# First full version: linear cross-attention plus top-2 mixture-of-experts block, hand-synchronised across five engines with hi/lo float32r projections

A Trainium2 kernel in raw Bass, reviewed for correctness before it was run.

## The reference

~~~python
import numpy as np
import jax
import jax.numpy as jnp
def _softmax(x, axis=-1):
    return jax.nn.softmax(x, axis=axis)
def _gelu(x):
    return jax.nn.gelu(x, approximate=True)
def _silu(x):
    return jax.nn.silu(x)
def _sigmoid(x):
    return jax.nn.sigmoid(x)
def _layernorm(x, axis=-1, eps=1e-05):
    m = jnp.mean(x, axis=axis, keepdims=True)
    v = jnp.var(x, axis=axis, keepdims=True)
    return (x - m) / jnp.sqrt(v + eps)
def _scatter_add(tgt, idx, src, axis=0):
    return tgt.at[idx].add(src)
def _segment_sum(src, seg, n):
    return jax.ops.segment_sum(src, seg, n)
kernel_name = 'mk_xattn_ffn_d1_seqx_r4_b990bf'
def setup_inputs(seed: int=0):
    np.random.seed(seed)
    _w = jnp.asarray
    def _rec_inputs():
        import jax
        import jax.numpy as jnp
        _rk = jax.random.key(seed)
        x = -0.000125 + 0.9999 * jax.random.normal(jax.random.fold_in(_rk, 1), (4, 512, 512), jnp.float32)
        _lenS = 512 - jax.random.randint(jax.random.fold_in(_rk, 7), (4,), 0, max(1, 512 // 4) + 1, jnp.int32)
        _lenS2 = 1024 - jax.random.randint(jax.random.fold_in(_rk, 8), (4,), 0, max(1, 1024 // 4) + 1, jnp.int32)
        _ctx_2048P = jax.random.normal(jax.random.fold_in(_rk, 11), (4, 16, 512), jnp.float32)
        _ctx_2048c = jax.random.dirichlet(jax.random.fold_in(_rk, 511), 0.3 * jnp.ones((16,), jnp.float32), (4, 1024))
        _ctx_2048t = jnp.einsum('bsk,bkd->bsd', _ctx_2048c, _ctx_2048P)
        _ctx_2048t = _ctx_2048t * jax.lax.rsqrt(jnp.mean(jnp.square(_ctx_2048t)) + 1e-12) * 0.953939
        ctx_2048 = -1.52775e-05 + 0.999936 * (_ctx_2048t + 0.3 * jax.random.normal(jax.random.fold_in(_rk, 611), (4, 1024, 512), jnp.float32))
        return (x, ctx_2048)
    x, ctx_2048 = _rec_inputs()
    def _L0_xattn_setup():
        import jax, jax.numpy as jnp
        import numpy as np
        EPS = 1e-06
        NUM_HEADS = 16
        def _feature_map(x):
            return jnp.where(x > 0, x + 1.0, jnp.exp(x))
        key = jax.random.key(seed)
        ks = jax.random.split(key, 7)
        B, L, S, D = (4, 1024, 1024, 512)
        sc = 1.0 / np.sqrt(D)
        return {'query': jax.random.normal(ks[0], (B, L, D), jnp.float32), 'kv': jax.random.normal(ks[1], (B, S, D), jnp.float32), 'Wq': jax.random.normal(ks[2], (D, D), jnp.float32) * sc, 'Wg': jax.random.normal(ks[3], (D, D), jnp.float32) * sc, 'bg': jnp.ones((D,), jnp.float32), 'Wkv': jax.random.normal(ks[4], (2 * D, D), jnp.float32) * sc, 'Wo': jax.random.normal(ks[5], (D, D), jnp.float32) * sc}
    _L0_xattn_all = _L0_xattn_setup()
    _L0_xattn_in = {k: v for k, v in _L0_xattn_all.items() if k in ('Wq', 'Wg', 'bg', 'Wkv', 'Wo')}
    del _L0_xattn_all
    def _L0_ffn_setup():
        import jax, jax.numpy as jnp
        import numpy as np
        K_TOP = 2
        key = jax.random.key(seed)
        k0, k1, k2 = jax.random.split(key, 3)
        B, S, D, E, F = (4, 512, 512, 8, 512)
        x = jax.random.normal(k0, (B, S, D), dtype=jnp.float32)
        Wr = jax.random.normal(k1, (D, E), dtype=jnp.float32) * 0.02
        We = jax.random.normal(k2, (E, D, F), dtype=jnp.float32) * 0.02
        be = jnp.zeros((E, F), dtype=jnp.float32)
        return {'x': x, 'Wr': Wr, 'We': We, 'be': be}
    _L0_ffn_all = _L0_ffn_setup()
    _L0_ffn_in = {k: v for k, v in _L0_ffn_all.items() if k in ('Wr', 'We', 'be')}
    del _L0_ffn_all
    return {'x': x, 'ctx_2048': ctx_2048, 'L0_xattn_Wq': _L0_xattn_in['Wq'], 'L0_xattn_Wg': _L0_xattn_in['Wg'], 'L0_xattn_bg': _L0_xattn_in['bg'], 'L0_xattn_Wkv': _L0_xattn_in['Wkv'], 'L0_xattn_Wo': _L0_xattn_in['Wo'], 'L0_ffn_Wr': _L0_ffn_in['Wr'], 'L0_ffn_We': _L0_ffn_in['We'], 'L0_ffn_be': _L0_ffn_in['be']}
def reference(x, ctx_2048, L0_xattn_Wq, L0_xattn_Wg, L0_xattn_bg, L0_xattn_Wkv, L0_xattn_Wo, L0_ffn_Wr, L0_ffn_We, L0_ffn_be):
    import jax
    import jax.numpy as jnp
    def _L0_xattn_ref(query, kv, Wq, Wg, bg, Wkv, Wo):
        import jax, jax.numpy as jnp
        import numpy as np
        EPS = 1e-06
        NUM_HEADS = 16
        def _feature_map(x):
            return jnp.where(x > 0, x + 1.0, jnp.exp(x))
        B, L, D = query.shape
        S = kv.shape[1]
        H = NUM_HEADS
        hd = D // H
        q = query @ Wq.T
        gate = jax.nn.sigmoid(query @ Wg.T + bg)
        kvp = kv @ Wkv.T
        k, v = jnp.split(kvp, 2, axis=-1)
        q = _feature_map(q.reshape(B, L, H, hd).transpose(0, 2, 1, 3))
        k = _feature_map(k.reshape(B, S, H, hd).transpose(0, 2, 1, 3))
        v = v.reshape(B, S, H, hd).transpose(0, 2, 1, 3)
        kv_summary = jnp.einsum('bhsd,bhse->bhde', k, v)
        k_sum = k.sum(axis=-2)
        z = 1.0 / (jnp.einsum('bhld,bhd->bhl', q, k_sum)[..., None] + EPS)
        attn = jnp.einsum('bhld,bhde->bhle', q, kv_summary) * z
        attn = attn.transpose(0, 2, 1, 3).reshape(B, L, D)
        out = attn * gate @ Wo.T
        return out
    def _L0_ffn_ref(x, Wr, We, be):
        import jax, jax.numpy as jnp
        import numpy as np
        K_TOP = 2
        logits = jnp.einsum('bsd,de->bse', x, Wr)
        w, sel = jax.lax.top_k(logits, K_TOP)
        w = jax.nn.softmax(w, axis=-1)
        E = We.shape[0]
        gate = jnp.einsum('bsk,bske->bse', w, jax.nn.one_hot(sel, E, dtype=w.dtype))
        out = jnp.zeros(x.shape[:2] + (We.shape[2],), dtype=x.dtype)
        for e in range(E):
            out = out + gate[..., e:e + 1] * (jnp.einsum('bsd,df->bsf', x, We[e]) + be[e])
        return out
    x = x + _L0_xattn_ref(_layernorm(x, axis=-1), ctx_2048, L0_xattn_Wq, L0_xattn_Wg, L0_xattn_bg, L0_xattn_Wkv, L0_xattn_Wo)
    x = x + _L0_ffn_ref(_layernorm(x, axis=-1), L0_ffn_Wr, L0_ffn_We, L0_ffn_be)
    return x
_drawn_inputs = setup_inputs
def setup_inputs(seed=0):
    import zlib
    import numpy as np
    out = dict(_drawn_inputs(seed))
    spreads = {'L0_xattn_bg': (1.0, 0.2), 'L0_ffn_be': (0.0, 0.1)}
    factors = {}
    for name, (base, spread) in spreads.items():
        noise = np.random.default_rng([zlib.crc32(name.encode()), seed]).standard_normal(out[name].shape)
        drawn = base * np.exp(spread * noise) if base else spread * noise
        out[name] = jnp.asarray(drawn.astype(out[name].dtype))
    for name, factor in factors.items():
        out[name] = (out[name] * factor).astype(out[name].dtype)
    return out
~~~

## The kernel

A first version; none has passed the check yet.

The kernel computes layernorm, gated linear cross-attention with a residual, then layernorm and a top-2-of-8 expert layer with a residual, one batch per loop trip. Large projections run as three float32r products of high and low halves, while the router, the experts and the attention sums stay in fp32. Weights are transposed and split once. After that, every engine runs its own four-trip loop, ordered by counting semaphores whose thresholds are affine in the trip number. Two transpose banks, four rotating projection banks and two summary banks fill PSUM.

~~~python
from contextlib import ExitStack
import concourse.bass as bass
from concourse import mybir
F32 = mybir.dt.float32
F32R = mybir.dt.float32r
U32 = mybir.dt.uint32
ALU = mybir.AluOpType
ACT = mybir.ActivationFunctionType
P = 128
HEADS = 16
ATTN_EPS = 1e-6
NORM_EPS = 1e-5
def xattn_moe_kernel(nc, x, ctx_in, wq, wg, bg, wkv, wo, wr, we, be, out):
    B, L, D = x.shape
    S = ctx_in.shape[1]
    E = we.shape[0]
    KT = D // P
    ST = S // P
    TT = L // P
    G = D // P
    HG = HEADS // G
    HD = D // HEADS
    CW = P + HG
    assert L == D == 512 and S % (2 * P) == 0 and E == 8
    with ExitStack() as stack:
        def sb(name, shape, dt=F32):
            return stack.enter_context(nc.sbuf_tensor(name, shape, dt))
        def sem(name):
            return stack.enter_context(nc.semaphore(name))
        wraw = sb("wraw", [P, 2, 4, D])
        w_hi = sb("w_hi", [P, 5, KT, D], F32R)
        w_lo = sb("w_lo", [P, 5, KT, D], F32R)
        WK, WV, WQ, WG, WO = range(5)
        wr_sb = sb("wr_sb", [P, KT, E])
        bias_raw = sb("bias_raw", [64, D])
        bias = sb("bias", [64, D], F32R)
        pick = sb("pick", [64, 1 + E, P], F32R)
        ident = sb("ident", [P, P])
        mask = sb("mask", [P, CW])
        iota8 = sb("iota8", [P, E])
        mhalf = sb("mhalf", [P, TT])
        ctx_raw = sb("ctx_raw", [P, 2, 2, D])
        ctxT_hi = sb("ctxT_hi", [P, 2, KT, P], F32R)
        ctxT_lo = sb("ctxT_lo", [P, 2, KT, P], F32R)
        expk = sb("expk", [P, 2, D])
        khat = sb("khat", [P, 2, D])
        vones = sb("vones", [P, 2, G, CW])
        kvbd = sb("kvbd", [P, G, CW])
        x_raw = sb("x_raw", [P, TT, D])
        xn = sb("xn", [P, 2, D])
        xT_hi = sb("xT_hi", [P, KT, L], F32R)
        xT_lo = sb("xT_lo", [P, KT, L], F32R)
        expq = expk
        qhat = sb("qhat", [P, G, L])
        gate = sb("gate", [P, TT, D])
        pick_raw = gate[0:64, :, :].rearrange("p t d -> p (t d)")[:, 0:(1 + E) * P].rearrange("p (n c) -> p n c", n=1 + E)
        num = sb("num", [P, 2, D])
        ag = sb("ag", [P, 2, D])
        agT_hi = sb("agT_hi", [P, 2, KT, P], F32R)
        agT_lo = sb("agT_lo", [P, 2, KT, P], F32R)
        x2 = sb("x2", [P, TT, D])
        x2n = xn
        x2T = qhat[:, :, :].rearrange("p t (k c) -> p t k c", k=KT)
        stats = sb("stats", [P, 6])
        mv = sb("mv", [P, 2, TT, 2])
        rstd = sb("rstd", [P, 2, TT])
        den = sb("den", [P, 2, HEADS])
        z = sb("z", [P, 2, HEADS])
        route = sb("route", [P, 64])
        routei = sb("routei", [P, 8], U32)
        egate = sb("egate", [P, TT, E])
        tp = [stack.enter_context(nc.psum_tensor(f"tp{i}", [P, KT, P], F32)) for i in range(2)]
        pj = [stack.enter_context(nc.psum_tensor(f"pj{i}", [P, D], F32)) for i in range(4)]
        kvp = [stack.enter_context(nc.psum_tensor(f"kvp{i}", [P, 2, CW], F32)) for i in range(2)]
        w_loaded = [sem(f"w_loaded{i}") for i in range(2)]
        small_loaded = sem("small_loaded")
        x_loaded = sem("x_loaded")
        ctx_loaded = [sem(f"ctx_loaded{i}") for i in range(2)]
        we_loaded = [sem(f"we_loaded{i}") for i in range(2)]
        stored = sem("stored")
        consts = sem("consts")
        turned, hi_done, lo_done = sem("turned"), sem("hi_done"), sem("lo_done")
        k_done, v_done, kv_done = sem("k_done"), sem("v_done"), sem("kv_done")
        q_done, g_done, at_done = sem("q_done"), sem("g_done"), sem("at_done")
        wo_done, logit_done, moe_done = sem("wo_done"), sem("logit_done"), sem("moe_done")
        expk_done, mink_done, khat_done, v_copied = sem("expk_done"), sem("mink_done"), sem("khat_done"), sem("v_copied")
        kvbd_done = sem("kvbd_done")
        expq_done, minq_done, qhat_done, gate_done = sem("expq_done"), sem("minq_done"), sem("qhat_done"), sem("gate_done")
        mean_done, xn_done = sem("mean_done"), sem("xn_done")
        num_done, ag_done = sem("num_done"), sem("ag_done")
        x2_done, mean2_done, x2n_done = sem("x2_done"), sem("mean2_done"), sem("x2n_done")
        logit_copied, gap_done, gap_exp = sem("logit_copied"), sem("gap_done"), sem("gap_exp")
        egate_done = sem("egate_done")
        acc_done = sem("acc_done")
        dve_step, pool_step = sem("dve_step"), sem("pool_step")
        UNITS = ST + 3 * TT
        PER = {
            "turned": UNITS, "hi": UNITS, "lo": UNITS, "k": ST, "v": ST, "kv": 1, "q": G, "g": TT,
            "at": TT, "wo": TT, "logit": TT, "moe": E * TT, "expk": ST, "mink": ST, "khat": ST,
            "v_copied": ST, "kvbd": 1, "expq": G, "minq": G, "qhat": G, "gate": TT, "mean": 1, "xn": TT,
            "num": TT, "ag": TT, "x2": TT, "mean2": TT, "x2n": TT, "logit_copied": TT, "gap": TT,
            "gap_exp": TT, "egate": TT, "acc": E * TT,
        }
        SEMS = {
            "turned": turned, "hi": hi_done, "lo": lo_done, "k": k_done, "v": v_done, "kv": kv_done,
            "q": q_done, "g": g_done, "at": at_done, "wo": wo_done, "logit": logit_done, "moe": moe_done,
            "expk": expk_done, "mink": mink_done, "khat": khat_done, "v_copied": v_copied,
            "kvbd": kvbd_done, "expq": expq_done, "minq": minq_done, "qhat": qhat_done,
            "gate": gate_done, "mean": mean_done, "xn": xn_done, "num": num_done, "ag": ag_done,
            "x2": x2_done, "mean2": mean2_done, "x2n": x2n_done, "logit_copied": logit_copied,
            "gap": gap_done, "gap_exp": gap_exp, "egate": egate_done, "acc": acc_done,
        }
        def nth(name, b, i):
            return (b + 1) * PER[name] + i + 1
        USES = []
        for i in range(ST):
            USES += [("khat", i), ("v_copied", i)]
        USES += [("qhat", g) for g in range(G)]
        USES += [("gate", t) for t in range(TT)]
        for t in range(TT):
            USES += [("num", t), ("num", t)]
        USES += [("x2", t) for t in range(TT)]
        USES += [("logit_copied", t) for t in range(TT)]
        USES += [("acc", i) for i in range(E * TT)]
        assert len(USES) % 4 == 0
        FIRST_Q, FIRST_G = 2 * ST, 2 * ST + G
        FIRST_AT = FIRST_G + TT
        FIRST_WO = FIRST_AT + 2 * TT
        FIRST_LOGIT = FIRST_WO + TT
        FIRST_MOE = FIRST_LOGIT + TT
        X0, AG0, Z0 = ST, ST + TT, ST + 2 * TT
        block = stack.enter_context(nc.Block())
        @block.sync
        def _(sp):
            srcs = [wkv[0:D, :], wkv[D:2 * D, :], wq, wg, wo]
            for n, src in enumerate(srcs):
                if n >= 2:
                    sp.wait_ge(lo_done, KT * (n - 1))
                sp.dma_start(wraw[:, n % 2, :, :], src.rearrange("(a p) d -> p a d", p=P)).then_inc(w_loaded[n % 2], 16)
                if n == 0:
                    sp.dma_start(wr_sb[:, :, :], wr.rearrange("(k p) e -> p k e", p=P)).then_inc(small_loaded, 16)
                    sp.wait_ge(consts, 1)
                    for row in (0, 32):
                        sp.dma_start(bias_raw[row:row + 1, :], bg.rearrange("(a d) -> a d", a=1)).then_inc(small_loaded, 16)
                        sp.dma_start(bias_raw[row + 1:row + 1 + E, :], be).then_inc(small_loaded, 16)
            sp.wait_ge(lo_done, 5 * KT)
            with sp.Fori(0, B) as b:
                sp.wait_ge(x2_done, nth("x2", b, -1))
                sp.dma_start(x_raw[:, :, :], x[b, :, :].rearrange("(t p) d -> p t d", p=P)).then_inc(x_loaded, 16)
                for j in range(ST // 2):
                    sp.wait_ge(lo_done, nth("lo", b, 2 * j - 3) if j >= 2 else nth("lo", b, -1))
                    sp.dma_start(ctx_raw[:, j % 2, :, :],
                                 ctx_in[b, 2 * j * P:(2 * j + 2) * P, :].rearrange("(t p) d -> p t d", p=P)).then_inc(ctx_loaded[j % 2], 16)
                for e in range(E):
                    sp.wait_ge(moe_done, nth("moe", b, (e - 1) * TT - 1))
                    sp.dma_start(wraw[:, e % 2, :, :], we[e, :, :].rearrange("(k p) f -> p k f", p=P)).then_inc(we_loaded[e % 2], 16)
                for t in range(TT):
                    sp.wait_ge(acc_done, nth("acc", b, (E - 1) * TT + t))
                    sp.dma_start(out[b, t * P:(t + 1) * P, :], x2[:, t, :]).then_inc(stored, 16)
            sp.wait_ge(stored, 16 * B * TT)
        @block.gpsimd
        def _(pool):
            for name in ("mink", "minq", "xn", "x2n", "ag"):
                pool.sem_inc(SEMS[name], PER[name])
            nc.gpsimd.memset(bias_raw[:, :], 0.0).then_inc(consts, 1)
            nc.gpsimd.memset(ident[:, :], 0.0).then_inc(pool_step, 1)
            nc.gpsimd.memset(mask[:, :], 1.0).then_inc(pool_step, 1)
            nc.gpsimd.memset(pick_raw[:, :, :], 0.0).then_inc(pool_step, 1)
            nc.gpsimd.memset(mhalf[:, :], -0.5).then_inc(pool_step, 1)
            nc.gpsimd.memset(vones[:, :, :, P:CW], 1.0).then_inc(consts, 1)
            nc.gpsimd.iota(iota8[:, :], pattern=[[1, E]], base=0, channel_multiplier=0,
                           allow_small_or_imprecise_dtypes=True).then_inc(consts, 1)
            pool.wait_ge(pool_step, 4)
            for row in (0, 32):
                nc.gpsimd.affine_select(out=pick_raw[:, :, :], in_=pick_raw[:, :, :], compare_op=ALU.not_equal, fill=1.0,
                                        base=-row, pattern=[[-1, 1 + E], [0, P]], channel_multiplier=1).then_inc(pool_step, 1)
                pool.wait_ge(pool_step, 5 + row // 32)
            nc.gpsimd.tensor_copy(pick[:, :, :], pick_raw[:, :, :]).then_inc(consts, 1)
            nc.gpsimd.affine_select(out=ident[:, :], in_=ident[:, :], compare_op=ALU.not_equal, fill=1.0,
                                    base=0, pattern=[[-1, P]], channel_multiplier=1).then_inc(consts, 1)
            m4 = mask[:, 0:P].rearrange("p (h e) -> p h e", h=HG)
            for n, (ap, pat) in enumerate(((m4, [[-HD, HG], [0, HD]]), (mask[:, P:CW], [[-HD, HG]]))):
                nc.gpsimd.affine_select(out=ap, in_=ap, compare_op=ALU.is_ge, fill=0.0, base=0,
                                        pattern=pat, channel_multiplier=1).then_inc(pool_step, 1)
                pool.wait_ge(pool_step, 7 + 2 * n)
                nc.gpsimd.affine_select(out=ap, in_=ap, compare_op=ALU.is_ge, fill=0.0, base=HD - 1,
                                        pattern=[[-s, c] for s, c in pat], channel_multiplier=-1).then_inc(pool_step, 1)
                pool.wait_ge(pool_step, 8 + 2 * n)
            nc.gpsimd.memset(rstd[:, :, :], 0.0).then_inc(consts, 1)
            STEPS = 2 + 2 * TT
            base = 10
            with pool.Fori(0, B) as b:
                def rsqrt(slot, t0, nt, k):
                    nc.gpsimd.tensor_scalar(rstd[:, slot, t0:t0 + nt], mv[:, slot, t0:t0 + nt, 1], NORM_EPS, None,
                                            ALU.add).then_inc(pool_step, 1)
                    pool.wait_ge(pool_step, b * STEPS + base + k + 1)
                    nc.gpsimd.tensor_tensor(rstd[:, slot, t0:t0 + nt], rstd[:, slot, t0:t0 + nt], mhalf[:, 0:nt],
                                            ALU.pow).then_inc(pool_step, 1)
                    pool.wait_ge(pool_step, b * STEPS + base + k + 2)
                def min_k(i):
                    pool.wait_ge(expk_done, nth("expk", b, i))
                    nc.gpsimd.tensor_scalar(expk[:, i % 2, :], expk[:, i % 2, :], 1.0, None, ALU.min).then_inc(mink_done, 1)
                def norm_x(t):
                    pool.wait_ge(turned, nth("turned", b, X0 + t - 2 if t >= 2 else -1))
                    nc.gpsimd.tensor_scalar(xn[:, t % 2, :], x_raw[:, t, :], mv[:, 0, t, 0:1], rstd[:, 0, t:t + 1],
                                            ALU.subtract, ALU.mult).then_inc(xn_done, 1)
                for i in range(ST):
                    min_k(i)
                    if i == 3:
                        pool.wait_ge(mean_done, nth("mean", b, 0))
                        rsqrt(0, 0, TT, 0)
                    if i == ST - 4:
                        norm_x(0)
                    if i == ST - 3:
                        norm_x(1)
                        norm_x(2)
                    if i == ST - 2:
                        norm_x(3)
                for g in range(G):
                    pool.wait_ge(expq_done, nth("expq", b, g))
                    nc.gpsimd.tensor_scalar(expq[:, g % 2, :], expq[:, g % 2, :], 1.0, None, ALU.min).then_inc(minq_done, 1)
                for t in range(TT):
                    pool.wait_ge(num_done, nth("num", b, t))
                    pool.wait_ge(gate_done, nth("gate", b, t))
                    pool.wait_ge(turned, nth("turned", b, AG0 + t - 2 if t >= 2 else -1))
                    nc.gpsimd.tensor_tensor(ag[:, t % 2, :], num[:, t % 2, :], gate[:, t, :], ALU.mult).then_inc(ag_done, 1)
                for t in range(TT):
                    pool.wait_ge(mean2_done, nth("mean2", b, t))
                    rsqrt(1, t, 1, 2 + 2 * t)
                    pool.wait_ge(turned, nth("turned", b, Z0 + t - 2 if t >= 2 else -1))
                    nc.gpsimd.tensor_scalar(x2n[:, t % 2, :], x2[:, t, :], mv[:, 1, t, 0:1], rstd[:, 1, t:t + 1],
                                            ALU.subtract, ALU.mult).then_inc(x2n_done, 1)
        @block.scalar
        def _(act):
            for name in ("hi", "expk", "v_copied", "expq", "gate", "gap_exp"):
                if name != "hi":
                    act.sem_inc(SEMS[name], PER[name])
            for n in range(5):
                for k in range(KT):
                    act.wait_ge(turned, n * KT + k + 1)
                    nc.scalar.copy(w_hi[:, n, k, :], tp[(n * KT + k) % 2][:, :, :].rearrange("p a c -> p (a c)")).then_inc(hi_done, 1)
            with act.Fori(0, B) as b:
                def high(u, dst):
                    act.wait_ge(turned, nth("turned", b, u))
                    nc.scalar.copy(dst, tp[u % 2][:, :, :]).then_inc(hi_done, 1)
                def high_c(i):
                    act.wait_ge(v_done, nth("v", b, i - 2))
                    high(i, ctxT_hi[:, i % 2, :, :])
                def high_x(t):
                    high(X0 + t, xT_hi[:, :, t * P:(t + 1) * P])
                for i in range(ST):
                    if i == 0:
                        high_c(0)
                    if i + 1 < ST:
                        high_c(i + 1)
                    if i == ST - 2:
                        high_x(0)
                    if i == ST - 1:
                        high_x(1)
                        high_x(2)
                    act.wait_ge(k_done, nth("k", b, i))
                    act.wait_ge(khat_done, nth("khat", b, i - 2)) if i >= 2 else act.wait_ge(qhat_done, nth("qhat", b, i - 2))
                    nc.scalar.activation(expk[:, i % 2, :], pj[(2 * i) % 4][:, :], ACT.Exp).then_inc(expk_done, 1)
                    act.wait_ge(v_done, nth("v", b, i))
                    if i >= 2:
                        act.wait_ge(kv_done, b * ST + i - 1)
                    nc.scalar.copy(vones[:, i % 2, :, 0:P], pj[(2 * i + 1) % 4][:, :].rearrange("p (g c) -> p g c", g=G)).then_inc(v_copied, 1)
                high_x(3)
                for g in range(G):
                    act.wait_ge(q_done, nth("q", b, g))
                    act.wait_ge(qhat_done, nth("qhat", b, g - 2)) if g >= 2 else act.wait_ge(khat_done, nth("khat", b, ST + g - 2))
                    nc.scalar.activation(expq[:, g % 2, :], pj[(FIRST_Q + g) % 4][:, :], ACT.Exp).then_inc(expq_done, 1)
                for t in range(TT):
                    act.wait_ge(g_done, nth("g", b, t))
                    nc.scalar.activation(gate[:, t, :], pj[(FIRST_G + t) % 4][:, :], ACT.Sigmoid).then_inc(gate_done, 1)
                for t in range(TT):
                    act.wait_ge(wo_done, nth("wo", b, t - 2))
                    high(AG0 + t, agT_hi[:, t % 2, :, :])
                for t in range(TT):
                    high(Z0 + t, x2T[:, t, :, :])
                    act.wait_ge(gap_done, nth("gap", b, t))
                    nc.scalar.activation(route[:, 17:18], route[:, 16:17], ACT.Exp).then_inc(gap_exp, 1)
        @block.vector
        def _(dve):
            for name in ("khat", "kvbd", "qhat", "mean", "num", "x2", "mean2", "logit_copied", "gap", "egate", "acc"):
                dve.sem_inc(SEMS[name], PER[name])
            for n in range(5):
                for k in range(KT):
                    dve.wait_ge(hi_done, n * KT + k + 1)
                    nc.vector.tensor_tensor(w_lo[:, n, k, :], tp[(n * KT + k) % 2][:, :, :].rearrange("p a c -> p (a c)"),
                                            w_hi[:, n, k, :].bitcast(F32), ALU.subtract).then_inc(lo_done, 1)
            dve.wait_ge(small_loaded, 80)
            dve.wait_ge(consts, 1)
            nc.vector.tensor_copy(bias[:, :], bias_raw[:, :]).then_inc(dve_step, 1)
            dve.wait_ge(dve_step, 1)
            nc.vector.tensor_tensor(bias[32:64, :], bias_raw[32:64, :], bias[32:64, :].bitcast(F32),
                                    ALU.subtract).then_inc(consts, 1)
            STEPS_Q = 2 * TT + 2 * TT + 2 * TT + 8 * TT
            base = 1
            with dve.Fori(0, B) as b:
                count = [0]
                def link(ins):
                    count[0] += 1
                    ins.then_inc(dve_step, 1)
                    dve.wait_ge(dve_step, b * STEPS_Q + base + count[0])
                def low(u, dst, hi):
                    dve.wait_ge(hi_done, nth("hi", b, u))
                    nc.vector.tensor_tensor(dst, tp[u % 2][:, :, :], hi.bitcast(F32), ALU.subtract).then_inc(lo_done, 1)
                def low_c(i):
                    low(i, ctxT_lo[:, i % 2, :, :], ctxT_hi[:, i % 2, :, :])
                def low_x(t):
                    low(X0 + t, xT_lo[:, :, t * P:(t + 1) * P], xT_hi[:, :, t * P:(t + 1) * P])
                def stats_x(t):
                    if t == 0:
                        dve.wait_ge(x_loaded, b * 16 + 16)
                        dve.wait_ge(xn_done, nth("xn", b, -1))
                    link(nc.vector.bn_stats(stats[:, :], x_raw[:, t, :]))
                    agg = nc.vector.bn_aggr(mv[:, 0, t, :], stats[:, :])
                    if t < TT - 1:
                        link(agg)
                    else:
                        agg.then_inc(mean_done, 1)
                for i in range(ST):
                    if i == 0:
                        low_c(0)
                    if i + 1 < ST:
                        low_c(i + 1)
                    if i == ST - 2:
                        low_x(0)
                    if i == ST - 1:
                        low_x(1)
                        low_x(2)
                    dve.wait_ge(mink_done, nth("mink", b, i))
                    if i >= 2:
                        dve.wait_ge(kv_done, b * ST + i - 1)
                    nc.vector.scalar_tensor_tensor(khat[:, i % 2, :], pj[(2 * i) % 4][:, :], 1.0, expk[:, i % 2, :],
                                                   ALU.add, ALU.max).then_inc(khat_done, 1)
                    if i < TT:
                        stats_x(i)
                low_x(3)
                dve.wait_ge(kv_done, b * ST + ST)
                for h in range(2):
                    m = mask[:, :].rearrange("p (a c) -> p a c", a=1).broadcast_to((P, 2, CW))
                    last = nc.vector.tensor_tensor(kvbd[:, 2 * h:2 * h + 2, :], kvp[h][:, :, :], m, ALU.mult)
                last.then_inc(kvbd_done, 1)
                for g in range(G):
                    dve.wait_ge(minq_done, nth("minq", b, g))
                    nc.vector.scalar_tensor_tensor(qhat[:, g, :], pj[(FIRST_Q + g) % 4][:, :], 1.0, expq[:, g % 2, :],
                                                   ALU.add, ALU.max).then_inc(qhat_done, 1)
                def attend(t):
                    dve.wait_ge(at_done, nth("at", b, t))
                    for h in range(2):
                        last = nc.vector.tensor_scalar(
                            den[:, t % 2, 8 * h:8 * h + 8].rearrange("p (g c) -> p g c", g=2),
                            pj[(FIRST_AT + 2 * t + h) % 4][:, 0:2 * CW].rearrange("p (g c) -> p g c", g=2)[:, :, P:CW],
                            ATTN_EPS, None, ALU.add)
                    link(last)
                    link(nc.vector.reciprocal(z[:, t % 2, :], den[:, t % 2, :]))
                    dve.wait_ge(ag_done, nth("ag", b, t - 2))
                    for h in range(2):
                        for g in range(2):
                            zz = z[:, t % 2, 8 * h + 4 * g:8 * h + 4 * g + 4].rearrange("p (c a) -> p c a", a=1)
                            last = nc.vector.tensor_tensor(
                                num[:, t % 2, (2 * h + g) * P:(2 * h + g + 1) * P].rearrange("p (c e) -> p c e", c=HG),
                                pj[(FIRST_AT + 2 * t + h) % 4][:, g * CW:g * CW + P].rearrange("p (c e) -> p c e", c=HG),
                                zz.broadcast_to((P, HG, HD)), ALU.mult)
                    last.then_inc(num_done, 1)
                def low_a(t):
                    low(AG0 + t, agT_lo[:, t % 2, :, :], agT_hi[:, t % 2, :, :])
                def residual(t):
                    dve.wait_ge(wo_done, nth("wo", b, t))
                    nc.vector.tensor_tensor(x2[:, t, :], pj[(FIRST_WO + t) % 4][:, :], x_raw[:, t, :], ALU.add).then_inc(x2_done, 1)
                    dve.wait_ge(x2_done, nth("x2", b, t))
                    link(nc.vector.bn_stats(stats[:, :], x2[:, t, :]))
                    nc.vector.bn_aggr(mv[:, 1, t, :], stats[:, :]).then_inc(mean2_done, 1)
                    dve.wait_ge(mean2_done, nth("mean2", b, t))
                attend(0)
                attend(1)
                low_a(0)
                attend(2)
                low_a(1)
                attend(3)
                dve.wait_ge(stored, b * 16 * TT + 0) if False else None
                residual(0)
                low_a(2)
                residual(1)
                low_a(3)
                residual(2)
                residual(3)
                def router(t):
                    lg, top, gap, ex = route[:, 0:8], route[:, 8:16], route[:, 16:17], route[:, 17:18]
                    tot, w1, w2, idf, one = route[:, 18:19], route[:, 19:20], route[:, 20:21], route[:, 24:32], route[:, 32:40]
                    dve.wait_ge(logit_done, nth("logit", b, t))
                    nc.vector.tensor_copy(lg, pj[(FIRST_LOGIT + t) % 4][:, 0:E]).then_inc(logit_copied, 1)
                    dve.wait_ge(logit_copied, nth("logit_copied", b, t))
                    link(nc.vector.max(top, lg))
                    nc.vector.tensor_tensor(gap, top[:, 1:2], top[:, 0:1], ALU.subtract).then_inc(gap_done, 1)
                    link(nc.vector.max_index(routei[:, :], top, lg))
                    link(nc.vector.tensor_copy(idf, routei[:, :]))
                    dve.wait_ge(gap_exp, nth("gap_exp", b, t))
                    link(nc.vector.tensor_scalar(tot, ex, 1.0, None, ALU.add))
                    link(nc.vector.reciprocal(w1, tot))
                    link(nc.vector.tensor_tensor(w2, ex, w1, ALU.mult))
                    link(nc.vector.tensor_scalar(one, iota8[:, :], idf[:, 1:2], w2, ALU.is_equal, ALU.mult))
                    link(nc.vector.tensor_scalar(egate[:, t, :], iota8[:, :], idf[:, 0:1], w1, ALU.is_equal, ALU.mult))
                    nc.vector.tensor_tensor(egate[:, t, :], egate[:, t, :], one, ALU.add).then_inc(egate_done, 1)
                    dve.wait_ge(egate_done, nth("egate", b, t))
                for t in range(TT):
                    dve.wait_ge(lo_done, nth("lo", b, Z0 + t - 1))
                    dve.wait_ge(hi_done, nth("hi", b, Z0 + t))
                    dve.sem_inc(lo_done, 1)
                    router(t)
                for e in range(E):
                    for t in range(TT):
                        n = e * TT + t
                        dve.wait_ge(moe_done, nth("moe", b, n))
                        if e == 0:
                            dve.wait_ge(x2n_done, nth("x2n", b, t))
                        else:
                            dve.wait_ge(acc_done, nth("acc", b, n - TT))
                        nc.vector.scalar_tensor_tensor(x2[:, t, :], pj[(FIRST_MOE + n) % 4][:, :], egate[:, t, e:e + 1],
                                                       x2[:, t, :], ALU.mult, ALU.add).then_inc(acc_done, 1)
                dve.wait_ge(stored, b * 16 * TT + 16 * TT)
                assert count[0] <= STEPS_Q
                for _ in range(STEPS_Q - count[0]):
                    dve.sem_inc(dve_step, 1)
        @block.tensor
        def _(pe):
            for name in ("k", "v", "q", "g", "at", "wo", "logit", "moe"):
                pe.sem_inc(SEMS[name], PER[name])
            pe.wait_ge(consts, 6)
            for n in range(5):
                pe.wait_ge(w_loaded[n % 2], 16 * (n // 2 + 1))
                for k in range(KT):
                    u = n * KT + k
                    if u >= 2:
                        pe.wait_ge(lo_done, u - 1)
                    for a in range(4):
                        last = nc.tensor.transpose(tp[u % 2][:, a, :], wraw[:, n % 2, a, k * P:(k + 1) * P], ident[:, :])
                    last.then_inc(turned, 1)
            pe.wait_ge(consts, 7)
            with pe.Fori(0, B) as b:
                def free(n):
                    name, i = USES[n - 4]
                    pe.wait_ge(SEMS[name], nth(name, b, i if n >= 4 else i - PER[name]))
                def turn(u, src):
                    pe.wait_ge(lo_done, nth("lo", b, u - 2))
                    for k in range(KT):
                        last = nc.tensor.transpose(tp[u % 2][:, k, :], src[:, k * P:(k + 1) * P], ident[:, :])
                    last.then_inc(turned, 1)
                def three(out_ap, s_hi, s_lo, m_hi, m_lo, bias_row=None):
                    for k in range(KT):
                        nc.tensor.matmul(out_ap, s_hi(k), m_hi(k), start=(k == 0), stop=False)
                        nc.tensor.matmul(out_ap, s_hi(k), m_lo(k), start=False, stop=False)
                        last = nc.tensor.matmul(out_ap, s_lo(k), m_hi(k), start=False, stop=(k == KT - 1 and bias_row is None))
                    if bias_row is not None:
                        last = nc.tensor.matmul(out_ap, pick[:, bias_row, :], bias[:, :], start=False, stop=True)
                    return last
                def turn_c(i):
                    pe.wait_ge(ctx_loaded[(i // 2) % 2], b * 32 + 16 * (i // 4 + 1))
                    turn(i, ctx_raw[:, (i // 2) % 2, i % 2, :])
                def turn_x(t):
                    pe.wait_ge(xn_done, nth("xn", b, t))
                    turn(X0 + t, xn[:, t % 2, :])
                def kv_project(i):
                    pe.wait_ge(lo_done, nth("lo", b, i))
                    for j, (w, done) in enumerate(((WK, k_done), (WV, v_done))):
                        free(2 * i + j)
                        three(pj[(2 * i + j) % 4][:, :], lambda k: ctxT_hi[:, i % 2, k, :], lambda k: ctxT_lo[:, i % 2, k, :],
                              lambda k: w_hi[:, w, k, :], lambda k: w_lo[:, w, k, :]).then_inc(done, 1)
                def kv_sum(i):
                    pe.wait_ge(khat_done, nth("khat", b, i))
                    pe.wait_ge(v_copied, nth("v_copied", b, i))
                    if i == 0:
                        pe.wait_ge(kvbd_done, nth("kvbd", b, -1))
                    for g in range(G):
                        last = nc.tensor.matmul(kvp[g // 2][:, g % 2, :], khat[:, i % 2, g * P:(g + 1) * P], vones[:, i % 2, g, :],
                                                start=(i == 0 and g % 2 == 0), stop=(i == ST - 1), skip_group_check=True)
                    last.then_inc(kv_done, 1)
                for i in range(ST):
                    if i == 0:
                        turn_c(0)
                    if i + 1 < ST:
                        turn_c(i + 1)
                    if i == ST - 2:
                        turn_x(0)
                    if i == ST - 1:
                        turn_x(1)
                        turn_x(2)
                    kv_project(i)
                    if i >= 1:
                        kv_sum(i - 1)
                turn_x(3)
                kv_sum(ST - 1)
                pe.wait_ge(lo_done, nth("lo", b, X0 + TT - 1))
                for g in range(G):
                    free(FIRST_Q + g)
                    three(pj[(FIRST_Q + g) % 4][:, :], lambda k: w_hi[:, WQ, k, g * P:(g + 1) * P], lambda k: w_lo[:, WQ, k, g * P:(g + 1) * P],
                          lambda k: xT_hi[:, k, :], lambda k: xT_lo[:, k, :]).then_inc(q_done, 1)
                for t in range(TT):
                    free(FIRST_G + t)
                    three(pj[(FIRST_G + t) % 4][:, :], lambda k: xT_hi[:, k, t * P:(t + 1) * P], lambda k: xT_lo[:, k, t * P:(t + 1) * P],
                          lambda k: w_hi[:, WG, k, :], lambda k: w_lo[:, WG, k, :], bias_row=0).then_inc(g_done, 1)
                def attend(t):
                    if t == 0:
                        pe.wait_ge(kvbd_done, nth("kvbd", b, 0))
                        pe.wait_ge(qhat_done, nth("qhat", b, G - 1))
                    for h in range(2):
                        free(FIRST_AT + 2 * t + h)
                        for g in range(2 * h, 2 * h + 2):
                            last = nc.tensor.matmul(pj[(FIRST_AT + 2 * t + h) % 4][:, (g % 2) * CW:(g % 2 + 1) * CW],
                                                    qhat[:, g, t * P:(t + 1) * P], kvbd[:, g, :], start=True, stop=True,
                                                    skip_group_check=True)
                    last.then_inc(at_done, 1)
                def turn_a(t):
                    pe.wait_ge(ag_done, nth("ag", b, t))
                    turn(AG0 + t, ag[:, t % 2, :])
                def project_out(t):
                    pe.wait_ge(lo_done, nth("lo", b, AG0 + t))
                    free(FIRST_WO + t)
                    three(pj[(FIRST_WO + t) % 4][:, :], lambda k: agT_hi[:, t % 2, k, :], lambda k: agT_lo[:, t % 2, k, :],
                          lambda k: w_hi[:, WO, k, :], lambda k: w_lo[:, WO, k, :]).then_inc(wo_done, 1)
                attend(0)
                attend(1)
                turn_a(0)
                attend(2)
                turn_a(1)
                attend(3)
                project_out(0)
                turn_a(2)
                project_out(1)
                turn_a(3)
                project_out(2)
                project_out(3)
                for t in range(TT):
                    pe.wait_ge(x2n_done, nth("x2n", b, t))
                    turn(Z0 + t, x2n[:, t % 2, :])
                    pe.wait_ge(hi_done, nth("hi", b, Z0 + t))
                    free(FIRST_LOGIT + t)
                    for k in range(KT):
                        last = nc.tensor.matmul(pj[(FIRST_LOGIT + t) % 4][:, 0:E], x2T[:, t, k, :], wr_sb[:, k, :],
                                                start=(k == 0), stop=(k == KT - 1))
                    last.then_inc(logit_done, 1)
                for e in range(E):
                    pe.wait_ge(we_loaded[e % 2], b * 16 * (E // 2) + 16 * (e // 2 + 1))
                    for t in range(TT):
                        n = e * TT + t
                        free(FIRST_MOE + n)
                        for k in range(KT):
                            nc.tensor.matmul(pj[(FIRST_MOE + n) % 4][:, :], x2T[:, t, k, :], wraw[:, e % 2, k, :], start=(k == 0), stop=False)
                        nc.tensor.matmul(pj[(FIRST_MOE + n) % 4][:, :], pick[:, 1 + e, :], bias[:, :], start=False, stop=True).then_inc(moe_done, 1)
_INS = ["x", "ctx_2048", "L0_xattn_Wq", "L0_xattn_Wg", "L0_xattn_bg", "L0_xattn_Wkv", "L0_xattn_Wo",
        "L0_ffn_Wr", "L0_ffn_We", "L0_ffn_be"]
_OUTS = [((4, 512, 512), "float32")]
def kernel(**inputs):
    import numpy as _np
    import concourse.bacc as _bacc
    from concourse import mybir as _mybir
    from concourse.bass_utils import run_bass_kernel_spmd as _run
    nc = _bacc.Bacc("TRN2", target_bir_lowering=False, num_devices=1)
    arrays, args = {}, []
    for name in _INS:
        a = _np.ascontiguousarray(inputs[name])
        arrays[f"in_{name}_dram"] = a
        args.append(nc.dram_tensor(f"in_{name}_dram", a.shape, _mybir.dt.from_np(a.dtype), kind="ExternalInput").ap())
    for i, (shape, dtype) in enumerate(_OUTS):
        dt = _mybir.dt.from_np(_np.dtype(dtype))
        args.append(nc.dram_tensor(f"out_{i}_dram", shape, dt, kind="ExternalOutput").ap())
    xattn_moe_kernel(nc, *args)
    r = _run(nc, [arrays], core_ids=[0])
    got = tuple(r.results[0][f"out_{i}_dram"] for i in range(len(_OUTS)))
    return got[0]
~~~

## The check

The check is the build for the chip, then a run in the instruction-level simulator with its race detector on. The run must end, and the outputs must be finite and agree with the reference within bounds. The ways it can end:

A. it passes
B. a data race: two accesses to the same memory (SBUF, PSUM or DRAM) that nothing orders, a PSUM bank conflict among them
C. a semaphore race: a wait that different increments can meet, or an increment or clear that is not ordered with a wait and can change what the wait sees
D. deadlock or hang: instructions wait on each other for ever, whether the build finds the cycle, the simulator stops, or the run times out
E. NaN or inf turns up in an output or on the way
F. wrong values: finite, but they differ from the reference by more than the check allows
G. a read of memory that was never written or still holds another tile's data, or an access out of bounds
H. the build refuses the kernel: no space, an operand or instruction that the hardware rules do not allow, or a check of the builder such as low-precision accumulation
I. the chip stops the program with an error

## The review, before the run

Constants: ST=8, TT=G=KT=4, CW=132, UNITS=20, `len(USES)`=72.

**Semaphore counts.** `nth` gives `(b+1)*PER+i+1`, so each counter must hold PER before trip 0.
- The four compute engines add PER with `sem_inc`. `turned`, `hi` and `lo` get their 20 from the 5*KT setup units.
- Per trip these three count 8+4+4+4=20. The router's `dve.sem_inc(lo_done, 1)` supplies the last four for `lo`, after waiting for the previous `lo` and for `hi`.
- `dve_step`: 7 links in `stats_x`, 8 in `attend`, 4 in `residual`, 32 in `router`, so 51 of 56. Five `sem_inc` calls fill the rest.
- `pool_step`: 10 in setup, then 10 per trip.
- `consts`: six from Pool and one from DVE. DVE's follows its 20 subtractions, which need PE past `wait_ge(consts, 6)`, so no wait can be met by the wrong increment.

**DMA semaphores.** `w_loaded`, `ctx_loaded` and `we_loaded` are split by parity, and the next DMA on each follows proof that its consumer passed the earlier wait. `stored` and `small_loaded` are waited on only at full totals: 64 per trip, and 80.

**PSUM.**
- `turn` waits for `lo(u-2)`, and `lo` follows ACT's read, so `tp` is never read by two engines at once.
- `free(n)` waits for the last reader of use n-4. For n<4 the negative index reaches acc 28..31 of the previous trip, and 72%4=0 keeps the banks aligned.
- K and Q banks are read by ACT and then by DVE, ordered through Pool's min.
- The second `attend` matmul's `start=True` clears only written-bits; the first result is already complete.
- In `kv_sum`, only g even starts a bank. The odd group finds cleared bits and overwrites, as the PSUM page of the Trainium skill describes.

**Aliases.**
- `expq = expk`: ACT waits for khat 6 and 7 before Q, and for the previous trip's qhat before K.
- `x2n = xn`: ordered through `turned` and, for the first two, through `wo_done` and `mean2_done`.
- `x2T` over `qhat`: ACT writes after `turned(Z0+t)`, which follows every attend in PE order.
- `pick_raw` in `gate`: copied out before consts 7.

**Other reuse.**
- `wraw` for expert e waits for moe index `(e-1)*TT-1`, the last use of expert e-2, across trips too.
- `x2` is overwritten only after DVE's `stored` wait.
- `x_raw` reloads after all four `x2_done`.
- `agT_lo` and `ctxT_lo` inherit order from ACT's wait on `wo_done` or `v_done`.

**Deadlock.** The tightest spot is Pool's `norm_x(2)` at i=5, which waits for `turn_x(0)` at PE i=6. That needs xn 0 and lo 6, and DVE produces lo 6 before khat 5. `norm_x(3)` waits for `turn_x(1)`, which needs lo 7 and khat 5, both available. The attend, turn_a and project_out interleave matches on PE, ACT and DVE.

**Same-engine hazards.** DVE and Pool read-after-write chains go through `link`, `pool_step` or an explicit wait. Multi-instruction groups increment on the last, relying on in-order completion.

**Numerics and layout.**
- `max(x+1, min(exp x, 1))` equals the feature map.
- Mask columns P..CW select the key sum per head. Head order 8h+4g+c matches between `den`, `z` and `num`.
- `pick` rows n and 32+n add the high and low bias.
- Top-2 softmax as 1/(1+e) and e/(1+e) is right.
- The dropped lo*lo term is negligible.

**Space.** SBUF sums to about 209,560 bytes per partition, under about 208 KiB, with some 3 KB spare.

**Least trust.** `kvp` tensors are 1056 bytes each, and nothing in the code pins them to banks. If the allocator packed them, `kvp1[:, 1, :]` would span bytes 1584 to 2112 and cross a bank, and the starts would clear each other. The count 2+4+2=8 suggests that one bank per tensor is intended. Next come the tight SBUF total and Pool's `ALU.pow` in `tensor_tensor`; a refusal would land there.

A 60%, B 6%, C 4%, D 5%, E 1%, F 8%, G 2%, H 13%, I 1%.

Forecast: A.

## The result

The version passed the check.

## Why

The pass has no ablated run beside it. The orderings below are read from the code and every slip is not run.

**Projection banks.** Seventy-two uses rotate over four `pj` banks, and `free(n)` waits for the reader of use n-4. For n below 4 the Python index goes negative and reaches acc 28 to 31. `i - PER[name]` turns that into the previous trip, and the initial `sem_inc` of 32 lets trip 0 through. The `assert len(USES) % 4 == 0` keeps the bank number aligned across trips. With one use more and no assert, the wait at a trip's start would name a reader of a different bank. The order there would then rest on `kv_project`'s wait for `lo`, which DVE raises in a new trip after the earlier trip's accumulations.

**Transpose banks.** `turn` waits for `nth("lo", b, u - 2)`. In the attention half, `lo` follows ACT's copy and then DVE's subtraction on the same bank. In the router, DVE has no subtraction, so `dve.sem_inc(lo_done, 1)` stands in for it. Without that line `lo_done` would stop at 16 of 20 units per trip. DVE's second router step, which waits for lo of Z0, would then never continue.

**Step counters.** DVE uses 7+8+4+32=51 links per trip against `STEPS_Q` of 56, and the closing loop adds 5. Without the filler, trip 1's first link would wait for 56+1+1=58 while the counter stood at 1+51+1=53, which is a hang.

**Context sums.** Two groups share each `kvp` tensor, and `start=(i == 0 and g % 2 == 0)` starts only the even one. The odd group finds cleared bits and overwrites, an idiom the Trainium skill's PSUM page allows for disjoint columns. With `start=(i == 0)`, the odd start would clear the even group's bits. At i=1 the even group would overwrite its sum and lose the first 128 context rows.

**Pool's place for `norm_x(2)`.** In code order, Pool waits after `min_k(5)` for `turn_x(0)`, which PE issues at i=6. That transpose needs lo 6, which DVE makes at the start of i=5, after khat 4. khat 4 needs mink 4 and `kv_sum(2)`, and neither waits on a later Pool step, so the chain closes with one step to spare. Had the wait stood before `min_k(4)`, DVE would stop at khat 4, PE would lack lo 6, and Pool would wait for ever.

**Shared buffers.** `x2n = xn` has a weak explicit wait for t below 2: `-1` names only the previous trip. The order comes from `mean2_done`, which follows `wo_done` on PE, which follows all four `turn_x`. `x2T` lies over `qhat`; ACT writes it after `turned` of Z0+t, later than every `attend` on PE.

**Operands and values.** Each VectorE instruction that reads PSUM takes one tensor from it, and any other input lies in SBUF. `max(x+1, min(exp x, 1))` gives x+1 above zero and exp x below. Of the four products of halves, the code leaves out low times low.

**Space.** SBUF comes to 209,560 bytes per partition, below about 208 KiB, and the build accepted it.

**Not settled.** The pass does not show which waits are needed, how wide the numerical margin is, or whether the high/low split was required. It argues against the two `kvp` tensors sharing a bank, since starts in a shared bank would have damaged the sums, but the placement itself is not shown.

## On a chip

The pass leaves open how float32r products, GpSimd's `ALU.pow` and the activation tables round on silicon; the Trainium skill's ScalarE page gives a measured `exp` error of up to 165 ULP for inputs in [1,2), and nothing shown bounds the other two. It also leaves open run time and whether VectorE groups that raise their semaphore only on the last instruction (`kvbd`, `den`, `num`) behave as simulated, which rests on the code's assumption of in-order completion.

## The review in hindsight

The forecast of A was right. What supported it most was counting each semaphore per trip instead of trusting the tables: "so 51 of 56. Five `sem_inc` calls fill the rest" and "The router's `dve.sem_inc(lo_done, 1)` supplies the last four for `lo`". Those two fillers keep the affine thresholds of `dve_step` and `lo_done` true from trip to trip. The trace of `norm_x(2)` through PE and DVE closed the spot the review called tightest, and the SBUF sum of 209,560 bytes is correct.

There are real gaps. The double buffer `vones` is never traced, nor are `khat`, `num` and `ag`. The order of `vones` is in the code: ACT waits for `kv_done` at `b * ST + i - 1` for i of 2 and more, and across trips `v_done` follows the earlier `kv_sum` on PE. The rule of one PSUM tensor input per VectorE instruction is not checked either, although `low`, `kvbd` and `num` all depend on it.

The place named as least trusted, the bank placement of `kvp0` and `kvp1`, could not be closed from the kernel's text, and the review said so fairly.

## What to carry to other kernels

When thresholds are computed as trip times a fixed count, add up every increment of one trip per semaphore, fillers and bare `sem_inc` included, and compare the sum with that count. When an engine skips its usual step in one phase, look for the line that still raises its counter and for the wait that orders it. When accumulation groups open at once share a PSUM bank, check that their columns are disjoint and that no later start clears the bits of a group still adding. When a wait names only the previous trip, follow the other semaphores until the order within this trip is found or shown to be missing.
